# A change to a kernel

A Trainium2 kernel in raw Bass. Each change is traced through the code before it is run; then its result is given, and at the end why.

## The inputs

The reference program's inputs, by name, type and shape:

~~~text
x: float32 [8192, 128]
adj: float32 [8192, 8192]
L0_gnn_W: float32 [128, 128]
L0_gnn_B: float32 [128]
L0_ffn_gate_w: float32 [128, 16]
L0_ffn_gate_b: float32 [16]
L0_ffn_w1: float32 [16, 128, 256]
L0_ffn_b1: float32 [16, 256]
L0_ffn_w2: float32 [16, 256, 128]
L0_ffn_b2: float32 [16, 128]
L0_ffn_gamma: float32 [128]
L0_ffn_beta: float32 [128]
~~~

## The kernel

This version passes the check below. Parts that the changes do not touch are left out, as marked.

~~~python
import math
import concourse.bass as bass
from concourse import mybir
from contextlib import ExitStack
F32 = mybir.dt.float32
BF16 = mybir.dt.bfloat16
I32 = mybir.dt.int32
U32 = mybir.dt.uint32
ALU = mybir.AluOpType
ACT = mybir.ActivationFunctionType
AX = mybir.AxisListType
P = 128
# ... lines 13 to 15 left out
def gnn_moe_kernel(nc, x, adj, gnn_w, gnn_b, gate_w, gate_b, w1, b1, w2, b2, gamma, beta, out):
    N, D = x.shape
    E, _, F = w1.shape
    FT = F // P
    K = 2
    TB = 4
    ROWS = TB * P
    GROUPS = N // ROWS
# ... lines 24 to 27 left out
    PPG = CHUNKS * PAIRS
    STEPS = GROUPS * PPG
    WSLOTS = 3
    TSLOTS = 3
    X_PARTS = RING // 2
    BEHIND = 2
# ... lines 34 to 61 stand in the diff
        def sb(name, shape, dt=F32):
            return ctx.enter_context(nc.sbuf_tensor(name, shape, dt))
        def sem(name):
            return ctx.enter_context(nc.semaphore(name))
        chunk = sb("chunk", [P, RING, TB, JC])
        wT = sb("wT", [P, WSLOTS, 2 * ROWS])
        msg = sb("msg", [P, N // P, D])
        xs = sb("xs", [P, N // P, D])
        blobs = sb("blobs", [P, E, BLOB])
        gws = sb("gws", [P, E])
        wgs = sb("wgs", [P, D])
        bg_bc = sb("bg_bc", [P, D])
        gb_bc = sb("gb_bc", [P, E])
        gamma_bc = sb("gamma_bc", [P, D])
        beta_bc = sb("beta_bc", [P, D])
        ident = sb("ident", [P, P])
# ... lines 78 to 91 stand in the diff
        rstd = sb("rstd", [P, N // P])
        lnv = sb("lnv", [P, 2, TB])
# ... lines 94 to 109 left out
        share = sb("share", [P, N // P, K])
        hot = sb("hot", [P, K, TB, E])
# ... lines 112 to 114 left out
        ones16 = sb("ones16", [P, P], BF16)
        rank = sb("rank", [P, TB, E])
# ... lines 117 to 137 stand in the diff
        spent = msg[:, :, :].rearrange("p n d -> p (n d)")
# ... lines 139 to 154 stand in the diff
        acc = ctx.enter_context(nc.psum_tensor("acc", [P, ROWS], F32))
        misc = ctx.enter_context(nc.psum_tensor("misc", [P, ROWS], F32))
        first, second, third = [tp[(STEPS - i) % TSLOTS] for i in (3, 2, 1)]
        t_bank = [first[:, i * ROWS:i * ROWS + UW] for i in range(T_BANKS)]
        h_bank = [second[:, 0:FT * UW], second[:, ROWS:ROWS + FT * UW], third[:, 0:FT * UW]]
        o_bank = [third[:, ROWS:ROWS + UW], acc[:, 0:UW]]
        loaded = [sem(f"chunk_loaded{i}") for i in range(RING)]
        gate_in = sem("gate_in")
        weights_in = sem("weights_in")
# ... lines 164 to 172 left out
        turned = sem("turned")
        weighted = sem("weighted")
# ... lines 175 to 181 stand in the diff
        mv_ready = sem("mv_ready")
        lnv_ready = sem("lnv_ready")
# ... lines 184 to 189 left out
        y_stored = sem("y_stored")
        misc_full = sem("misc_full")
        misc_read = sem("misc_read")
        hot_ready = sem("hot_ready")
# ... lines 194 to 224 stand in the diff
        SETUP_MISC = 2
        def batch_of(u):
            return max(b for b in range(len(BATCHES)) if UNIT0[b] <= u)
# ... lines 228 to 234 stand in the diff
            at = (g - FIRST[b + 1] - 1) * PPG + m
# ... lines 236 to 252 stand in the diff
            return t[:, g * TB:(g + 1) * TB, :] if len(t.shape) == 3 else t[:, g * TB:(g + 1) * TB]
        @block.sync
        def _(sp):
            def load(g, c):
                sp.dma_start(chunk[:, c % RING, :, :],
                             adj_v[:, g, :, c * JC:(c + 1) * JC]).then_inc(loaded[c % RING], 16)
            sp.dma_start(wgs[:, :], gnn_w).then_inc(x_in, 16)
            sp.dma_start(bg_bc[:, :], row(gnn_b)).then_inc(x_in, 16)
            per = N // P // X_PARTS
            for c in range(RING):
                load(0, c)
# ... lines 264 to 271 stand in the diff
                            (blobs[:, :, B2:B2 + D],
                             b2.rearrange("(a e) d -> a e d", a=1).partition_broadcast(P).rearrange("p a e d -> p (a e) d")))
            def load_gate_weights():
                for dst, src in ((gws[:, :], gate_w), (gb_bc[:, :], row(gate_b)),
                                 (gamma_bc[:, :], row(gamma)), (beta_bc[:, :], row(beta))):
                    sp.dma_start(dst, src).then_inc(gate_in, 16)
            def load_expert_part(i):
                dst, src = expert_parts[i]
                with nc.allow_non_contiguous_dma(reason="the columns of the hidden bias, once"):
# ... lines 281 to 298 stand in the diff
                        break
                    sp.wait_ge(turned, (g * CHUNKS + c + 1) * PAIRS)
# ... lines 301 to 304 left out
                    if g == 1 and c % 2 == 0 and c // 2 < EXPERT_DMAS:
# ... lines 306 to 312 left out
            def load_rows(u):
                b = batch_of(u)
                if u == UNIT0[b]:
                    sp.wait_ge(table_ready, b + 1)
                    sp.wait_ge(padded, (b + 1) * E * 16)
                    sp.wait_ge(scattered, FIRST[b + 1] * KB * 16)
                    sp.wait_ge(spare_zero, len(BATCHES) * 16)
# ... lines 320 to 344 stand in the diff
                if g == GROUPS - 1:
                    sp.wait_ge(y_stored, GROUPS * 16)
                if g >= ZS:
                    sp.wait_ge(fin_ready, g - ZS + 1)
                sp.dma_start(zs[g % ZS].rearrange("p b d -> p (b d)"), y_kept[g, :, :]).then_inc(z_in[g % ZS], 16)
            def store_out(g):
# ... lines 351 to 371 stand in the diff
                sp.wait_ge(stored[i], GROUPS // FIN * 16)
        @block.gpsimd
        def _(pool):
            pool.memset(ident[:, :], 0.0).then_inc(blank, 1)
# ... lines 376 to 379 left out
            pool.wait_ge(blank, 2)
            pool.affine_select(out=ident[:, :], in_=ident[:, :], compare_op=ALU.not_equal, fill=1.0,
# ... lines 382 to 389 stand in the diff
                pool.iota(region0[:, b, :], pattern=[[REGION[b], E]], base=BASE[b], channel_multiplier=0,
                          allow_small_or_imprecise_dtypes=True).then_inc(const_ok, 1)
            pool.iota(unit_steps[:, :], pattern=[[P, max(BATCHES) * TB]], base=0, channel_multiplier=0,
# ... lines 393 to 402 stand in the diff
            def guess(g):
                pool.wait_ge(const_ok, CONSTS)
                pool.wait_ge(mv_ready, GROUPS + g + 1)
# ... lines 406 to 438 stand in the diff
            act.sem_inc(weighted, WSLOTS)
            act.wait_ge(const_ok, CONSTS)
            def slot(c):
                return chunk[:, c % RING, :, :]
            def log(g, c):
                act.wait_ge(masked, g * CHUNKS + c + 1)
                act.activation(slot(c), slot(c), ACT.Ln, bias=TINY).then_inc(logged, 1)
            def log_two(g, c):
                act.wait_ge(masked, g * CHUNKS + c + 2)
                two = chunk[:, c % RING:c % RING + 2, :, :].rearrange("p r b j -> p (r b j)")
                act.activation(two, two, ACT.Ln, bias=TINY).then_inc(logged, 2)
# ... lines 450 to 456 left out
            def guess(j, i, nth):
                act.wait_ge(mv_ready, j + 1)
                act.activation(lnv[:, i, :], mv_now[:, i, :, 1], ACT.Ln, bias=eps[:, 0:1]).then_inc(lnv_ready, 1)
                act.wait_ge(lnv_ready, nth + 1)
                act.activation(rs[:, i, :], lnv[:, i, :], ACT.Exp, scale=-0.5).then_inc(guessed, 1)
# ... lines 462 to 465 left out
            def keep_turned(j):
                act.wait_ge(misc_full, j * SETUP_MISC + 1)
                act.activation(yT[:, :], misc[:, :], ACT.Copy).then_inc(misc_read, 1)
            def guess_part(p):
# ... lines 470 to 472 left out
                act.activation(lnv_part[:, :], mv_part[:, p % 2, :, 1], ACT.Ln, bias=eps[:, 0:1]).then_inc(lnv_ready, 1)
# ... lines 474 to 501 left out
                        guess_part((c + 2) // PARTS_OF)
            def copy_rows(u):
# ... lines 504 to 519 stand in the diff
                if m == 4:
                    guess(2 * GROUPS + g, i, X_PARTS + g)
                if m == 7:
                    act.wait_ge(rs_ready, g + 1)
                    for b in range(TB):
                        ins = act.activation(zs[g % ZS][:, b, :], zs[g % ZS][:, b, :], ACT.Identity,
                                             bias=shift[:, i, b:b + 1], scale=rs[:, i, b:b + 1])
# ... lines 527 to 541 left out
        def _(dve):
            steps = [0]
            def done(ins):
                steps[0] += 1
                ins.then_inc(vec, 1)
            def need():
                dve.wait_ge(vec, steps[0])
# ... lines 549 to 553 left out
            def mask(g, c):
                dve.wait_ge(loaded[c % RING], (g * (CHUNKS // RING) + c // RING + 1) * 16)
                dve.scalar_tensor_tensor(out=slot(c), in0=slot(c), scalar=1.0, in1=slot(c),
                                         op0=ALU.is_lt, op1=ALU.mult).then_inc(masked, 1)
            def square(g, c):
                dve.wait_ge(inverted, g * CHUNKS + c + 1)
                dve.scalar_tensor_tensor(out=slot(c), in0=slot(c), scalar=2.0, in1=slot(c),
                                         op0=ALU.subtract, op1=ALU.mult).then_inc(squared, 1)
# ... lines 562 to 575 left out
            def refine_part(p):
# ... lines 577 to 581 left out
                dve.tensor_tensor(rstd[:, p * PARTS_OF * TB:(p + 1) * PARTS_OF * TB], rs_part[:, :], nt_part[:, :],
                                  ALU.mult).then_inc(normed, 1)
# ... lines 584 to 593 left out
            dve.tensor_scalar(wgs[:, :], wgs[:, :], PEAK, None, ALU.mult).then_inc(scaled, 1)
            dve.tensor_scalar(bg_bc[:, :], bg_bc[:, :], PEAK, None, ALU.mult).then_inc(scaled, 1)
# ... lines 596 to 601 left out
            dve.scalar_tensor_tensor(out=wgs[:, :], in0=misc[:, 0:D], scalar=-1.0 / D, in1=wgs[:, :],
                                     op0=ALU.mult, op1=ALU.add).then_inc(centred, 1)
# ... lines 604 to 609 left out
            def keep_messages(j):
                dve.wait_ge(misc_full, j * SETUP_MISC + 2)
                dve.wait_ge(normed, j // PARTS_OF + 1)
                for b in range(TB):
                    ins = dve.scalar_tensor_tensor(out=rows(msg, j)[:, b, :], in0=misc[:, b * D:(b + 1) * D],
# ... lines 615 to 640 left out
            def gate_slot(g, m):
                results = SETUP_MISC * GROUPS + g * MISC
                if m == 2:
                    dve.wait_ge(misc_full, results + 1)
                    dve.tensor_tensor(rows(xs, g), misc[:, :].rearrange("p (b d) -> p b d", b=TB),
                                      rows(xs, g), ALU.add).then_inc(misc_read, 1)
# ... lines 647 to 649 left out
                    row_moments(0)
                if m == 8:
# ... lines 652 to 657 stand in the diff
                                                rs[:, 0, b:b + 1], ALU.subtract, ALU.mult)
# ... lines 659 to 662 left out
                if m == 12:
                    dve.wait_ge(ln_ready, g + 1)
                    dve.tensor_tensor(rows(xs, g), rows(xs, g), beta_bc[:, :].unsqueeze(1).to_broadcast([P, TB, D]),
                                      ALU.add)
                if m == 14:
                    dve.wait_ge(misc_full, results + 3)
                    dve.tensor_tensor(logits[:, :, :], misc[:, 0:TB * E].rearrange("p (b e) -> p b e", b=TB),
                                      gb_bc[:, :].unsqueeze(1).to_broadcast([P, TB, E]), ALU.add).then_inc(misc_read, 1)
# ... lines 671 to 684 left out
                if m == 18:
                    need()
                    for k in range(K):
                        ins = dve.tensor_tensor(hot[:, k, :, :], iota_e[:, :].unsqueeze(1).to_broadcast([P, TB, E]),
                                                idxf[:, :, k:k + 1].to_broadcast([P, TB, E]), ALU.is_equal)
                    done(ins)
                if m == 19:
                    need()
                    dve.tensor_tensor(both[:, 0:TB, :], hot[:, 0, :, :], hot[:, 1, :, :], ALU.add).then_inc(hot_ready, 1)
                    link(dve.tensor_tensor(above[:, 1, :], hot[:, 0, 0, :], hot[:, 1, 0, :], ALU.add))
                    dve.wait_ge(hot_ready, 2 * g + 1)
                    for b in range(1, TB):
                        ins = dve.tensor_tensor(above[:, b + 1, :], above[:, b, :], both[:, b, :], ALU.add)
# ... lines 698 to 700 left out
                if m == 22:
                    dve.wait_ge(misc_full, results + 4)
                    done(dve.tensor_tensor(rank[:, :, :], misc[:, 0:TB * E].rearrange("p (b e) -> p b e", b=TB),
                                           nexts[:, :].unsqueeze(1).to_broadcast([P, TB, E]), ALU.add))
                if m == 23:
                    need()
                    dve.tensor_tensor(nexts[:, :], misc[:, TB * E:(TB + 1) * E], nexts[:, :], ALU.add).then_inc(misc_read, 1)
                    done(dve.tensor_tensor(picked[:, :, :, :], hot[:, :, :, :],
                                           rank[:, :, :].unsqueeze(1).to_broadcast([P, K, TB, E]), ALU.mult))
                if m == 24:
                    need()
# ... lines 712 to 718 stand in the diff
                    done(dve.tensor_scalar(dv[:, :], ed[:, :], 1.0, None, ALU.add))
                if m == 27:
                    need()
                    done(dve.reciprocal(dv[:, :], dv[:, :]))
                if m == 28:
                    need()
                    dve.tensor_copy(rows(share, g)[:, :, 0], dv[:, :])
                    done(dve.tensor_tensor(rows(share, g)[:, :, 1], ed[:, :], dv[:, :], ALU.mult))
# ... lines 727 to 733 stand in the diff
                    dve.wait_ge(misc_read, 1 + SETUP_MISC * GROUPS + FIRST[b + 1] * MISC)
                    dve.tensor_copy(ends[:, b, :], nexts[0:1, :]).then_inc(ends_ready, 1)
                    done(dve.tensor_tensor(count[:, :], nexts[:, :], first, ALU.subtract))
                if m == 1:
                    need()
                    if b + 1 < len(BATCHES):
# ... lines 740 to 746 stand in the diff
                    over = work[:, 0:E * most].rearrange("p (e k) -> p e k", e=E)
                    done(dve.reduce_sum(units_of[:, :], over, AX.X))
                if m == 3:
                    need()
                    below = work[:, 0:E * E].rearrange("p (e k) -> p e k", e=E)
                    done(dve.tensor_tensor(below, upto_e[:, :, :], units_of[:, :].unsqueeze(1).to_broadcast([P, E, E]),
                                           ALU.mult))
# ... lines 754 to 758 left out
                u_e, u_s = unit_e[:, 0:UNITS[b]], unit_s[:, 0:UNITS[b]]
                now = slice(UNIT0[b], UNIT0[b + 1])
# ... lines 761 to 770 left out
                if m == 8:
                    need()
                    done(dve.reduce_sum(u_s, many, AX.X))
                if m == 9:
                    need()
                    dve.tensor_scalar(e_tab[:, now], u_e, float(E - 1), None, ALU.min).then_inc(table_ready, 1)
                    done(dve.tensor_tensor(u_s, unit_no[:, 0:UNITS[b]], u_s, ALU.subtract))
                if m == 10:
                    need()
# ... lines 780 to 808 stand in the diff
                    dve.tensor_copy(ones16[:, :], ones[:, :]).then_inc(masks16, 1)
                    dve.wait_ge(gate_in, GATE_DMAS * 16)
                    dve.tensor_tensor(upto_e[:, :, :], iota_e[:, :].unsqueeze(2).to_broadcast([P, E, E]),
                                      iota_e[:, :].unsqueeze(1).to_broadcast([P, E, E]), ALU.is_ge)
                    done(dve.tensor_copy(nexts[:, :], region0[:, 0, :]))
# ... lines 814 to 828 left out
            experts = {}
            def fetch(u):
                b = batch_of(u)
                if u == 0:
                    dve.wait_ge(weights_in, EXPERT_DMAS * 16)
                if u == UNIT0[b]:
                    dve.wait_ge(table_ready, 2 * b + 2)
                if u == UNIT0[b] or u % AT_ONCE == 0:
                    upper = min(u // AT_ONCE * AT_ONCE + AT_ONCE, UNIT0[b + 1])
                    _, values = nc.values_load_multi_w_load_instructions(
# ... lines 839 to 867 stand in the diff
                if m == 2:
                    need()
                    dve.sem_inc(back_free, 1)
# ... lines 871 to 875 left out
                if m == 6:
                    need()
                    dve.scalar_tensor_tensor(out=shift[:, i, :], in0=mv_now[:, i, :, 0], scalar=-1.0, in1=rs[:, i, :],
                                             op0=ALU.mult, op1=ALU.mult).then_inc(rs_ready, 1)
                if m == 8:
                    dve.wait_ge(zn_ready, g + 1)
                    done(dve.tensor_tensor(z, z, gamma_bc[:, :].unsqueeze(1).to_broadcast([P, TB, D]), ALU.mult))
                if m == 9:
                    need()
                    if g >= FIN:
# ... lines 886 to 899 stand in the diff
                for g in range(GROUPS):
                    combine_slot(g, i - starts[g])
        @block.tensor
        def _(pe):
# ... lines 904 to 906 left out
            pe.matmul(misc[:, 0:D], ones[:, :], wgs[:, :], start=True, stop=True).then_inc(mean_full, 1)
# ... lines 908 to 961 left out
            for g in range(GROUPS):
                if g == 1:
                    pe.wait_ge(gate_in, GATE_DMAS * 16)
# ... lines 965 to 983 left out
            def turn_tile(u):
# ... lines 985 to 1005 stand in the diff
                    pe.wait_ge(weights_in, EXPERT_DMAS * 16)
                if u == UNIT0[b]:
                    pe.wait_ge(table_ready, 2 * b + 2)
                if u == UNIT0[b] or u % AT_ONCE == 0:
                    upper = min(u // AT_ONCE * AT_ONCE + AT_ONCE, UNIT0[b + 1])
# ... lines 1011 to 1028 stand in the diff
            turn_tile(1)
            products(GROUPS - 1, PPG - 2)
# ... lines 1031 to 1046 left out
def kernel(**inputs):
# ... lines 1048 to 1053 left out
    for name in _INS:
        a = _np.ascontiguousarray(inputs[name])
        arrays[f"in_{name}_dram"] = a
        args.append(nc.dram_tensor(f"in_{name}_dram", a.shape, _mybir.dt.from_np(a.dtype), kind="ExternalInput").ap())
    for i, (shape, dtype) in enumerate(_OUTS):
        dt = _mybir.dt.from_np(_np.dtype(dtype))
        args.append(nc.dram_tensor(f"out_{i}_dram", shape, dt, kind="ExternalOutput").ap())
# ... lines 1061 to 1064 left out
~~~

## The check

Each version is built for the chip and then run in the instruction-level simulator with its race detector on. The run must end, and the outputs must be finite and agree with the reference within bounds. A version can fail by a data race, a semaphore race, a deadlock, NaN or inf, wrong values, a read of memory that it has not written, or a refusal by the build. The simulator fills memory that was never written with NaN and refuses most reads of bytes that still belong to an earlier tile. The race detector takes semaphore waits and drains, with what follows from them, as order. Queue order serves between TensorE's matmuls and transposes, except in the row-tile case below; on another engine it does not order a compute instruction's write after an earlier compute instruction's read, whatever the distance. It also counts as data races, when nothing orders them, two engines on one PSUM bank and 32-partition quadrant, reads included; two matmuls from different row tiles of one tiling mode into one bank and quadrant; and two Pool instructions in which different Q7 cores both read or both write the same 16 partitions, the cores being counted from each operand's start partition. A wait on an engine's compute instruction covers its earlier compute instructions. Most reads of SBUF or PSUM bytes last written under another tensor's name are refused, padding included.

## Change 1, to the kernel above

~~~diff
--- before.py
+++ after.py
@@ -34,28 +34,27 @@
     PARTS_OF = GROUPS // X_PARTS
     SQUARE_LEAD, LOG_LEAD, MASK_LEAD, PAIR_LEAD = 2, 3, 4, 5
     assert PAIRS == 2 and CHUNKS % RING == 0 and RING % 2 == 0
-    BATCHES = (7, 5, 4)
-    TILES = (1, 2, 1)
-    UR = [t * P for t in TILES]
-    UW = max(UR)
+    BATCHES = (8, 5, 3)
+    UR, UW = P, P
+    WIDE = D + 1
+    DUMP = K * N
     FIRST = [sum(BATCHES[:b]) for b in range(len(BATCHES) + 1)]
     assert FIRST[-1] == GROUPS
-    REGION = [n * ROWS + u for n, u in zip(BATCHES, UR)]
-    BASE = [sum(E * r + u for r, u in zip(REGION[:b], UR)) for b in range(len(BATCHES) + 1)]
-    UNITS = [K * n * ROWS // u + E - 1 for n, u in zip(BATCHES, UR)]
+    REGION = [n * ROWS + UR for n in BATCHES]
+    BASE = [sum(E * r + UR for r in REGION[:b]) for b in range(len(BATCHES) + 1)]
+    UNITS = [K * n * ROWS // UR + E - 1 for n in BATCHES]
     UNIT0 = [sum(UNITS[:b]) for b in range(len(BATCHES) + 1)]
     NU = UNIT0[-1]
     MOST = max(UNITS)
-    PAIRS_OF = [(n + 1) // 2 for n in UNITS]
-    PAIR0 = [sum(PAIRS_OF[:b]) for b in range(len(BATCHES) + 1)]
     KB = K * TB
-    W1, B1, W2, B2 = 0, F, F + FT, F + FT + FT * D
-    SLOT, BLOB = F + FT, B2 + D
+    B1, W2, B2 = 0, FT, FT + FT * D
+    BLOB = B2 + D
     adj_v = adj.rearrange("(g b p) j -> p g b j", b=TB, p=P)
     out_v = out.rearrange("(g b p) d -> p g b d", b=TB, p=P)
     x_v = x.rearrange("(t p) d -> p t d", p=P)
-    rows_in = nc.dram_tensor("rows_in", [BASE[-1], D], F32).ap()
-    rows_out = [nc.dram_tensor(f"rows_out{b}", [n * UR[b], D], F32).ap() for b, n in enumerate(UNITS)]
+    rows_in = nc.dram_tensor("rows_in", [BASE[-1], WIDE], F32).ap()
+    by_token = nc.dram_tensor("by_token", [K * N + P, D], F32).ap()
+    by_token_v = by_token[0:K * N, :].rearrange("(g b p k) d -> p g b (k d)", b=TB, p=P, k=K)
     y_kept = nc.dram_tensor("y_kept", [GROUPS, P, TB * D], F32).ap()
     ctx = ExitStack()
     with ctx:
@@ -78,14 +77,15 @@
         ones = sb("ones", [P, P])
         before = sb("before", [P, P])
         eps = sb("eps", [P, 1])
-        zeros = sb("zeros", [P, UW // P * D])
+        pads = sb("pads", [P, WIDE])
         pool_carrier = sb("pool_carrier", [1, 3])
         iota_e = sb("iota_e", [P, E])
         upto_e = sb("upto_e", [P, E, E])
         region0 = sb("region0", [P, len(BATCHES), E])
         unit_steps = sb("unit_steps", [P, max(BATCHES) * TB])
         unit_no = sb("unit_no", [1, MOST])
-        y = sb("y", [P, TB, D])
+        y_wide = sb("y_wide", [P, K, TB, WIDE])
+        y = y_wide[:, 0, :, 0:D]
         yT = sb("yT", [P, ROWS])
         accT = yT
         stats = sb("stats", [P, TB, 6])
@@ -117,21 +117,17 @@
         picked = sb("picked", [P, K, TB, E])
         rowf = sb("rowf", [P, K, TB])
         row_now = sb("row_now", [P, K, TB], I32)
-        row_all = sb("row_all", [P, GROUPS, KB])
-        row_back = sb("row_back", [P, GROUPS, KB], I32)
         nexts = sb("nexts", [P, E])
         ends = sb("ends", [1, len(BATCHES), E], I32)
         count = sb("count", [P, E])
         units_of = sb("units_of", [P, E])
         units_to = sb("units_to", [P, E])
-        moves = sb("moves", [P, E])
-        move = sb("move", [P, max(BATCHES) * KB])
         unit_e = sb("unit_e", [1, MOST])
         unit_s = sb("unit_s", [1, MOST])
-        work = sb("work", [P, max(MOST * E, max(BATCHES) * KB * (E - 1))])
+        work = sb("work", [P, MOST * E])
         e_tab = sb("e_tab", [1, NU], I32)
         r_tab = sb("r_tab", [1, NU], I32)
-        SLOTS, RIN, RT, HT, RO, BACK, ZS, FIN = 10, 13, 4, 4, 4, 4, 3, 2
+        SLOTS, RIN, RT, HT, RO, BACK, ZS, FIN = 11, 32, 4, 4, 8, 4, 3, 2
         T_BANKS, H_BANKS, O_BANKS = 2, 3, 2
         TURN_LEAD, HIDDEN_LEAD = 4, 2
         ring = chunk[:, :, :, :].rearrange("p r b j -> p (r b j)")
@@ -139,16 +135,15 @@
         def carve(start, n, width, of=None):
             of = ring if of is None else of
             return [of[:, start + i * width:start + (i + 1) * width] for i in range(n)]
-        slots = carve(0, SLOTS, SLOT)
-        RIN_AT = SLOTS * SLOT
-        RO_AT = RIN_AT + RIN * UW
+        RO_AT = RIN * WIDE
         HALF = RING // 2 * TB * JC
-        rin = carve(RIN_AT, RIN, UW)
+        rin = carve(0, RIN, WIDE)
         rT = carve(0, RT, UW, spent)
         hT = carve(RT * UW, HT, FT * UW, spent)
-        ro = carve(RO_AT, RO, 2 * UW)
-        assert RO_AT + RO * 2 * UW <= HALF
-        back = [t.rearrange("p (k d) -> p k d", k=KB) for t in carve(HALF, BACK, KB * D)]
+        ro = carve(RO_AT, RO, D)
+        slots = carve(RO_AT + RO * D, SLOTS, F)
+        assert RO_AT + RO * D + SLOTS * F <= HALF
+        back = [t.rearrange("p (b k d) -> p b k d", b=TB, k=K) for t in carve(HALF, BACK, KB * D)]
         zs = [t.rearrange("p (b d) -> p b d", b=TB) for t in carve(HALF + BACK * KB * D, ZS, ROWS)]
         fin = [t.rearrange("p (b d) -> p b d", b=TB) for t in carve(HALF + BACK * KB * D + ZS * ROWS, FIN, ROWS)]
         tp = [ctx.enter_context(nc.psum_tensor(f"tp{i}", [P, 2 * ROWS], F32)) for i in range(TSLOTS)]
@@ -175,7 +170,7 @@
         added = sem("added")
         accT_out = sem("accT_out")
         blank = sem("blank")
-        zeros_ok = sem("zeros_ok")
+        pads_ok = sem("pads_ok")
         const_ok = sem("const_ok")
         masks16 = sem("masks16")
         vec = sem("vector_step")
@@ -194,31 +189,33 @@
         diff_ready = sem("diff_ready")
         exp_ready = sem("exp_ready")
         rows_ready = sem("rows_ready")
+        twin_in = sem("twin_in")
+        ids_ready = sem("ids_ready")
         carried = sem("carried")
         scattered = sem("scattered")
         spare_zero = sem("spare_zero")
         ends_ready = sem("ends_ready")
         padded = sem("padded")
         table_ready = sem("table_ready")
-        idx_ready = sem("idx_ready")
         rin_full = [sem(f"rin_full{i}") for i in range(RIN)]
         rin_turned = sem("rin_turned")
         rT_ready = sem("rT_ready")
-        slot_full = sem("slot_full")
+        slot_full = [sem(f"slot_full{i}") for i in range(SLOTS)]
         hid_full = sem("hid_full")
         hT_ready = sem("hT_ready")
         o_full = sem("o_full")
         ro_ready = sem("ro_ready")
-        ro_out = [sem(f"ro_out{i}") for i in range(RO)]
+        sent = [sem(f"sent{i}") for i in range(RO)]
         back_in = [sem(f"back_in{i}") for i in range(BACK)]
         back_free = sem("back_free")
         z_in = [sem(f"z_in{i}") for i in range(ZS)]
         fin_ready = sem("fin_ready")
         stored = [sem(f"stored{i}") for i in range(FIN)]
         block = ctx.enter_context(nc.Block())
-        AT_ONCE, AHEAD = 16, 7
-        GATE_DMAS, EXPERT_DMAS = 4, 4 + FT
+        AT_ONCE, AHEAD, SLOT_AHEAD = 16, 13, 9
+        GATE_DMAS, EXPERT_DMAS = 4, 3 + FT
         POOL_CONSTS = 8 + len(BATCHES)
+        GUESS_AT, SCATTER_AT = 7, 52
         CONSTS = POOL_CONSTS + 3
         MASKS16 = 2
         MISC = 4
@@ -228,7 +225,7 @@
         GATE_PACE = 2
         TABLE_AT, PADS_AT = 59, 66
         TAIL_TABLES = len(BATCHES) - 1
-        TABLE_STEPS = 17
+        TABLE_STEPS = 13
         def table_step(b, g, m):
             room = (GROUPS - FIRST[b + 1] - 1) * PPG
             stride = min(5, (room - 2) // TABLE_STEPS)
@@ -236,17 +233,16 @@
             if at in (0, 1):
                 return at
             return 1 + (at - 1) // stride if at > 0 and (at - 1) % stride == 0 else -1
-        COMBINE_WAIT, COMBINE_PACE, COMBINE_LONG = 8, 6, 11
+        COMBINE_WAIT, COMBINE_PACE, COMBINE_LONG = 12, 6, 11
         starts = []
         for b, n in enumerate(BATCHES):
             for _ in range(n):
                 at = UNIT0[b + 1] + COMBINE_WAIT
-                pace = COMBINE_PACE if starts and UR[batch_of(starts[-1])] > P else COMBINE_LONG
-                starts.append(max(at, starts[-1] + pace) if starts else at)
+                starts.append(max(at, starts[-1] + COMBINE_PACE) if starts else at)
         LAST = starts[-1] + COMBINE_LONG + 2
-        def pair_of(u):
-            b = batch_of(u)
-            return PAIR0[b] + (u - UNIT0[b]) // 2, (u - UNIT0[b]) % 2
+        def all_sent(engine, count):
+            for i in range(RO):
+                engine.wait_ge(sent[i], (count - i + RO - 1) // RO * 16)
         def row(t):
             return t.rearrange("(a d) -> a d", a=1).partition_broadcast(P)
         def rows(t, g):
@@ -264,8 +260,7 @@
                 if c % 2 == 0:
                     part = slice(c // 2 * per, (c // 2 + 1) * per)
                     sp.dma_start(xs[:, part, :], x_v[:, part, :]).then_inc(x_part[c // 2], 16)
-            expert_parts = ((blobs[:, :, W1:W1 + F], w1.rearrange("e h f -> h e f")),
-                            (blobs[:, :, W2:W2 + D], w2[:, 0:P, :].rearrange("e f h -> f e h")),
+            expert_parts = ((blobs[:, :, W2:W2 + D], w2[:, 0:P, :].rearrange("e f h -> f e h")),
                             (blobs[:, :, W2 + D:W2 + 2 * D], w2[:, P:2 * P, :].rearrange("e f h -> f e h")),
                             *[(blobs[:, :, B1 + t:B1 + t + 1], b1[:, t * P:(t + 1) * P].rearrange("e p -> p e").unsqueeze(2))
                               for t in range(FT)],
@@ -281,18 +276,18 @@
                     sp.dma_start(dst, src).then_inc(weights_in, 16)
             def store_y(g):
                 sp.wait_ge(ln_ready, g + 1)
-                sp.dma_start(y_kept[g, :, :], y[:, :, :].rearrange("p b d -> p (b d)")).then_inc(y_stored, 16)
+                sp.dma_start(y_wide[:, 1, :, 0:D], y[:, :, :]).then_inc(twin_in, 16)
+                sp.dma_start(y_kept[g, :, :].rearrange("p (b d) -> p b d", b=TB), y[:, :, :]).then_inc(y_stored, 16)
             region_ends, unit_rows = {}, {}
             def pad(b, e):
                 if e == 0:
                     sp.wait_ge(ends_ready, b + 1)
-                    sp.wait_ge(zeros_ok, 2)
+                    sp.wait_ge(pads_ok, 3)
                     _, values = nc.values_load_multi_w_load_instructions(
-                        ends[0:1, b, :], engines=[mybir.EngineType.SP], min_val=0, max_val=BASE[-1] - UW,
+                        ends[0:1, b, :], engines=[mybir.EngineType.SP], min_val=0, max_val=BASE[-1] - UR,
                         skip_runtime_bounds_check_because="a region's start plus the rows counted in it")
                     region_ends.update(zip(range(E), values))
-                sp.dma_start(rows_in[bass.ds(region_ends[e], UR[b]), :].rearrange("(p t) d -> p (t d)", t=TILES[b]),
-                             zeros[:, 0:UR[b]]).then_inc(padded, 16)
+                sp.dma_start(rows_in[bass.ds(region_ends[e], UR), :], pads[:, :]).then_inc(padded, 16)
             for g in range(GROUPS):
                 for c in range(CHUNKS):
                     if g == GROUPS - 1 and c + RING >= CHUNKS:
@@ -320,25 +315,34 @@
                 if u == UNIT0[b] or u % AT_ONCE == 0:
                     upper = min(u // AT_ONCE * AT_ONCE + AT_ONCE, UNIT0[b + 1])
                     _, values = nc.values_load_multi_w_load_instructions(
-                        r_tab[0:1, u:upper], engines=[mybir.EngineType.SP], min_val=0, max_val=BASE[-1] - UW,
+                        r_tab[0:1, u:upper], engines=[mybir.EngineType.SP], min_val=0, max_val=BASE[-1] - UR,
                         skip_runtime_bounds_check_because="the table is clamped to the batch's last rows")
                     unit_rows.update(zip(range(u, upper), values))
                 if u >= RIN:
                     sp.wait_ge(rin_turned, u - RIN + 1)
-                sp.dma_start(rin[u % RIN][:, 0:UR[b]],
-                             rows_in[bass.ds(unit_rows[u], UR[b]), :].rearrange("(p t) d -> p (t d)", t=TILES[b])
-                             ).then_inc(rin_full[u % RIN], 16)
-            def store_rows(u):
+                    sp.wait_ge(sent[(u - RIN) % RO], ((u - RIN) // RO + 1) * 16)
+                sp.dma_start(rin[u % RIN], rows_in[bass.ds(unit_rows[u], UR), :]).then_inc(rin_full[u % RIN], 16)
+            first_layers = {}
+            def load_slot(u):
                 b = batch_of(u)
-                q, half = pair_of(u)
-                if half == 0 and u + 1 < UNIT0[b + 1]:
-                    return
-                sp.wait_ge(ro_ready, u + 1)
-                n = (half + 1) * UR[b]
-                at = (u - half - UNIT0[b]) * UR[b]
-                sp.dma_start(rows_out[b][at:at + n, :].rearrange("(a p t) d -> p a t d", p=P, t=TILES[b]),
-                             ro[q % RO][:, 0:n].rearrange("p (a t d) -> p a t d", a=half + 1, t=TILES[b])
-                             ).then_inc(ro_out[q % RO], 16)
+                if u == UNIT0[b]:
+                    sp.wait_ge(table_ready, 2 * b + 2)
+                if u == UNIT0[b] or u % AT_ONCE == 0:
+                    upper = min(u // AT_ONCE * AT_ONCE + AT_ONCE, UNIT0[b + 1])
+                    _, values = nc.values_load_multi_w_load_instructions(
+                        e_tab[0:1, u:upper], engines=[mybir.EngineType.SP], min_val=0, max_val=E - 1,
+                        skip_runtime_bounds_check_because="a count of experts, clamped to the last one")
+                    first_layers.update(zip(range(u, upper), values))
+                if u >= SLOTS:
+                    sp.wait_ge(hid_full, u - SLOTS + 1)
+                sp.dma_start(slots[u % SLOTS], w1[bass.ds(first_layers[u], 1), :, :].rearrange("a h f -> (a h) f")).then_inc(slot_full[u % SLOTS], 16)
+            def load_back(g):
+                b = max(b for b in range(len(BATCHES)) if FIRST[b] <= g)
+                if g == FIRST[b]:
+                    all_sent(sp, UNIT0[b + 1])
+                if g >= BACK:
+                    sp.wait_ge(back_free, g - BACK + 1)
+                sp.dma_start(back[g % BACK].rearrange("p b k d -> p b (k d)"), by_token_v[:, g, :, :]).then_inc(back_in[g % BACK], 16)
             def load_z(g):
                 if g == 0:
                     sp.wait_ge(y_stored, (GROUPS - 1) * 16)
@@ -351,21 +355,24 @@
                 sp.wait_ge(fin_ready, g + 1)
                 sp.dma_start(out_v[:, g, :, :], fin[g % FIN]).then_inc(stored[g % FIN], 16)
             sp.wait_ge(turned, (GROUPS - 1) * PPG + PPG - RING // 2 * PAIRS)
-            for u in range(RIN):
+            for u in range(AHEAD):
                 load_rows(u)
+            for u in range(SLOT_AHEAD):
+                load_slot(u)
             sp.wait_ge(turned, STEPS)
             for i in range(LAST + 2):
-                if 1 <= i <= NU:
-                    store_rows(i - 1)
-                if i + RIN < NU:
-                    load_rows(i + RIN)
+                if i + AHEAD < NU:
+                    load_rows(i + AHEAD)
+                if i + SLOT_AHEAD < NU:
+                    load_slot(i + SLOT_AHEAD)
                 if i == 11 * GATE_PACE:
                     store_y(GROUPS - 1)
                 if 0 <= i - PADS_AT < E:
                     pad(len(BATCHES) - 1, i - PADS_AT)
                 for g in range(GROUPS):
-                    if i == starts[g] - COMBINE_PACE:
+                    if i == starts[g] - 1:
                         load_z(g)
+                        load_back(g)
                     if i == starts[g] + COMBINE_LONG + 1:
                         store_out(g)
             for i in range(FIN):
@@ -382,8 +389,9 @@
                                base=0, pattern=[[-1, P]], channel_multiplier=1).then_inc(const_ok, 1)
             pool.affine_select(out=before[:, :], in_=before[:, :], compare_op=ALU.is_gt, fill=0.0,
                                base=0, pattern=[[1, P]], channel_multiplier=-1).then_inc(const_ok, 1)
-            pool.memset(zeros[:, :], 0.0).then_inc(zeros_ok, 1)
-            pool.memset(pool_carrier[:, :], 0.0).then_inc(zeros_ok, 1)
+            pool.memset(pads[:, 0:D], 0.0).then_inc(pads_ok, 1)
+            pool.iota(pads[:, D:WIDE].bitcast(I32), pattern=[[1, 1]], base=DUMP, channel_multiplier=1).then_inc(pads_ok, 1)
+            pool.memset(pool_carrier[:, :], 0.0).then_inc(pads_ok, 1)
             pool.iota(iota_e[:, :], pattern=[[1, E]], base=0, channel_multiplier=0,
                       allow_small_or_imprecise_dtypes=True).then_inc(const_ok, 1)
             for b in range(len(BATCHES)):
@@ -393,10 +401,9 @@
                       allow_small_or_imprecise_dtypes=True).then_inc(const_ok, 1)
             pool.iota(unit_no[:, :], pattern=[[1, MOST]], base=0, channel_multiplier=0,
                       allow_small_or_imprecise_dtypes=True).then_inc(const_ok, 1)
-            pool.wait_ge(zeros_ok, 2)
+            pool.wait_ge(pads_ok, 3)
             for b in range(len(BATCHES)):
-                pool.dma_start(rows_in[BASE[b + 1] - UR[b]:BASE[b + 1], :].rearrange("(p t) d -> p (t d)", t=TILES[b]),
-                               zeros[:, 0:UR[b]]).then_inc(spare_zero, 16)
+                pool.dma_start(rows_in[BASE[b + 1] - UR:BASE[b + 1], :], pads[:, :]).then_inc(spare_zero, 16)
             def carry():
                 pool.tensor_tensor(pool_carrier[0:1, 0:1], pool_carrier[0:1, 1:2], pool_carrier[0:1, 2:3],
                                    ALU.mult).then_inc(carried, 1)
@@ -406,33 +413,39 @@
                 pool.tensor_scalar(spread[:, :], mv_now[:, 0, :, 1], EPS, None, ALU.add).then_inc(spread_ready, 1)
                 pool.wait_ge(spread_ready, g + 1)
                 pool.tensor_tensor(rs[:, 0, :], spread[:, :], minus_half[:, :], ALU.pow).then_inc(guessed, 1)
-            for g in range(GROUPS):
-                guess(g)
+            def name_rows(g):
+                pool.wait_ge(scattered, g * KB * 16)
+                for k in range(K):
+                    pool.iota(y_wide[:, k, :, D].bitcast(I32), pattern=[[K * P, TB]], base=g * K * ROWS + k,
+                              channel_multiplier=K).then_inc(ids_ready, 1)
+            def scatter(g):
                 if g:
                     pool.wait_ge(carried, g)
                 pool.wait_ge(rows_ready, g + 1)
+                pool.wait_ge(twin_in, (g + 1) * 16)
+                pool.wait_ge(ids_ready, (g + 1) * K)
                 carry()
                 for k in range(K):
                     for b in range(TB):
                         pool.indirect_dma_start(
                             rows_in, bass.IndirectOffsetOnAxis(row_now[:, k, b:b + 1].bitcast(U32), 0),
-                            y[:, b, :], None).then_inc(scattered, 16)
-            def results_there(b):
-                for i in range(RO):
-                    pool.wait_ge(ro_out[i], (PAIR0[b + 1] - i + RO - 1) // RO * 16)
-            for b, n in enumerate(BATCHES):
-                for g in range(FIRST[b], FIRST[b + 1]):
-                    pool.wait_ge(carried, GROUPS + g)
-                    if g == FIRST[b]:
-                        results_there(b)
-                        pool.wait_ge(idx_ready, b + 1)
-                    if g >= BACK:
-                        pool.wait_ge(back_free, g - BACK + 1)
-                    carry()
-                    for kb in range(KB):
-                        pool.indirect_dma_start(
-                            back[g % BACK][:, kb, :], None, rows_out[b],
-                            bass.IndirectOffsetOnAxis(row_back[:, g, kb:kb + 1].bitcast(U32), 0)).then_inc(back_in[g % BACK], 16)
+                            y_wide[:, k, b, :], None).then_inc(scattered, 16)
+            def send(u):
+                pool.wait_ge(ro_ready, u + 1)
+                pool.indirect_dma_start(
+                    by_token, bass.IndirectOffsetOnAxis(rin[u % RIN][:, D:WIDE].bitcast(U32), 0),
+                    ro[u % RO], None).then_inc(sent[u % RO], 16)
+            for g in range(GROUPS - 1):
+                guess(g)
+                name_rows(g)
+                scatter(g)
+            for u in range(NU):
+                if u == GUESS_AT:
+                    guess(GROUPS - 1)
+                    name_rows(GROUPS - 1)
+                if u == SCATTER_AT:
+                    scatter(GROUPS - 1)
+                send(u)
         @block.scalar
         def _(act):
             act.preload_act_table_set("natural_log_exp_and_others")
@@ -504,16 +517,26 @@
                 act.wait_ge(rin_turned, u + 1)
                 if u >= RT:
                     act.wait_ge(hid_full, u - RT + 1)
-                n = UR[batch_of(u)]
-                act.activation(rT[u % RT][:, 0:n], t_bank[u % T_BANKS][:, 0:n], ACT.Copy).then_inc(rT_ready, 1)
+                act.activation(rT[u % RT], t_bank[u % T_BANKS], ACT.Copy).then_inc(rT_ready, 1)
+            hidden_biases = {}
             def relu_hidden(u):
+                b = batch_of(u)
+                if u == 0:
+                    act.wait_ge(weights_in, EXPERT_DMAS * 16)
+                if u == UNIT0[b]:
+                    act.wait_ge(table_ready, 2 * b + 2)
+                if u == UNIT0[b] or u % AT_ONCE == 0:
+                    upper = min(u // AT_ONCE * AT_ONCE + AT_ONCE, UNIT0[b + 1])
+                    _, values = nc.values_load_multi_w_load_instructions(
+                        e_tab[0:1, u:upper], engines=[mybir.EngineType.Activation], min_val=0, max_val=E - 1,
+                        skip_runtime_bounds_check_because="a count of experts, clamped to the last one")
+                    hidden_biases.update(zip(range(u, upper), values))
                 act.wait_ge(hid_full, u + 1)
                 if u >= HT:
                     act.wait_ge(o_full, u - HT + 1)
-                n = UR[batch_of(u)]
                 for t in range(FT):
-                    ins = act.activation(hT[u % HT][:, t * n:(t + 1) * n], h_bank[u % H_BANKS][:, t * n:(t + 1) * n],
-                                         ACT.Relu, bias=slots[u % SLOTS][:, B1 + t:B1 + t + 1])
+                    ins = act.activation(hT[u % HT][:, t * UR:(t + 1) * UR], h_bank[u % H_BANKS][:, t * UR:(t + 1) * UR], ACT.Relu,
+                                         bias=blobs[:, bass.ds(hidden_biases[u], 1), B1 + t:B1 + t + 1].rearrange("p a f -> p (a f)"))
                 ins.then_inc(hT_ready, 1)
             def combine_slot(g, m):
                 i = g % 2
@@ -652,6 +675,7 @@
                     refine(X_PARTS + g, 0, rs[:, 0, :])
                     need()
                     dve.wait_ge(scattered, g * KB * 16)
+                    dve.wait_ge(twin_in, g * 16)
                     dve.wait_ge(y_stored, g * 16)
                     for b in range(TB):
                         ins = dve.tensor_scalar(y[:, b, :], rows(xs, g)[:, b, :], mv_now[:, 0, b, 0:1],
@@ -712,7 +736,6 @@
                     done(dve.reduce_sum(rowf[:, :, :], picked[:, :, :, :], AX.X))
                 if m == 25:
                     need()
-                    done(dve.tensor_copy(row_all[:, g, :], rowf[:, :, :].rearrange("p k b -> p (k b)")))
                     dve.tensor_copy(row_now[:, :, :], rowf[:, :, :]).then_inc(rows_ready, 1)
                 if m == 26:
                     dve.wait_ge(exp_ready, g + 1)
@@ -727,7 +750,7 @@
                 if m == 29:
                     need()
             def table_slot(b, m):
-                n, most = BATCHES[b], BATCHES[b] * ROWS // UR[b]
+                n, most = BATCHES[b], BATCHES[b] * ROWS // UR
                 first = region0[:, b, :]
                 if m == 0:
                     need()
@@ -740,7 +763,7 @@
                         done(dve.tensor_copy(nexts[:, :], region0[:, b + 1, :]))
                     over = work[:, 0:E * most].rearrange("p (e k) -> p e k", e=E)
                     done(dve.tensor_tensor(over, count[:, :].unsqueeze(2).to_broadcast([P, E, most]),
-                                           unit_steps[:, 0:n * TB:TILES[b]].unsqueeze(1).to_broadcast([P, E, most]),
+                                           unit_steps[:, 0:n * TB].unsqueeze(1).to_broadcast([P, E, most]),
                                            ALU.is_gt))
                 if m == 2:
                     need()
@@ -780,29 +803,10 @@
                     done(dve.tensor_scalar(u_e, u_e, float(REGION[b]), float(BASE[b]), ALU.mult, ALU.add))
                 if m == 11:
                     need()
-                    done(dve.scalar_tensor_tensor(out=u_s, in0=u_s, scalar=float(UR[b]), in1=u_e, op0=ALU.mult, op1=ALU.add))
+                    done(dve.scalar_tensor_tensor(out=u_s, in0=u_s, scalar=float(UR), in1=u_e, op0=ALU.mult, op1=ALU.add))
                 if m == 12:
                     need()
-                    dve.tensor_scalar(r_tab[:, now], u_s, float(BASE[b + 1] - UR[b]), None, ALU.min).then_inc(table_ready, 1)
-                    done(dve.tensor_scalar(moves[:, :], units_of[:, :], float(UR[b]), -float(REGION[b]), ALU.mult, ALU.add))
-                wide = [P, n * KB, E - 1]
-                moved = work[:, 0:n * KB * (E - 1)].rearrange("p (r e) -> p r e", e=E - 1)
-                flat = row_all[:, FIRST[b]:FIRST[b + 1], :].rearrange("p g k -> p (g k)")
-                if m == 13:
-                    need()
-                    done(dve.tensor_tensor(moved, flat.unsqueeze(2).to_broadcast(wide),
-                                           first[:, 1:E].unsqueeze(1).to_broadcast(wide), ALU.is_ge))
-                if m == 14:
-                    need()
-                    done(dve.tensor_tensor(moved, moved, moves[:, 0:E - 1].unsqueeze(1).to_broadcast(wide), ALU.mult))
-                if m == 15:
-                    need()
-                    done(dve.reduce_sum(move[:, 0:n * KB], moved, AX.X))
-                if m == 16:
-                    need()
-                    dve.scalar_tensor_tensor(out=row_back[:, FIRST[b]:FIRST[b + 1], :].rearrange("p g k -> p (g k)"),
-                                             in0=flat, scalar=-float(BASE[b]), in1=move[:, 0:n * KB],
-                                             op0=ALU.add, op1=ALU.add).then_inc(idx_ready, 1)
+                    dve.tensor_scalar(r_tab[:, now], u_s, float(BASE[b + 1] - UR), None, ALU.min).then_inc(table_ready, 1)
             for g in range(GROUPS):
                 if g == 1:
                     dve.tensor_copy(before16[:, :], before[:, :]).then_inc(masks16, 1)
@@ -839,29 +843,23 @@
                         e_tab[0:1, u:upper], engines=[mybir.EngineType.DVE], min_val=0, max_val=E - 1,
                         skip_runtime_bounds_check_because="a count of experts, clamped to the last one")
                     experts.update(zip(range(u, upper), values))
-                if u >= SLOTS:
-                    dve.wait_ge(hT_ready, u - SLOTS + 1)
-                dve.tensor_copy(slots[u % SLOTS], blobs[:, bass.ds(experts[u], 1), 0:SLOT].rearrange("p a f -> p (a f)")).then_inc(slot_full, 1)
             def add_bias(u):
                 dve.wait_ge(o_full, u + 1)
-                q, half = pair_of(u)
-                if q >= RO and half == 0:
-                    dve.wait_ge(ro_out[q % RO], q // RO * 16)
-                n, t = UR[batch_of(u)], TILES[batch_of(u)]
-                dve.tensor_tensor(ro[q % RO][:, half * n:(half + 1) * n].rearrange("p (t d) -> p t d", t=t),
-                                  o_bank[u % O_BANKS][:, 0:n].rearrange("p (t d) -> p t d", t=t),
-                                  blobs[:, bass.ds(experts[u], 1), B2:B2 + D].to_broadcast([P, t, D]),
+                if u >= RO:
+                    dve.wait_ge(sent[u % RO], u // RO * 16)
+                dve.tensor_tensor(ro[u % RO], o_bank[u % O_BANKS],
+                                  blobs[:, bass.ds(experts[u], 1), B2:B2 + D].rearrange("p a d -> p (a d)"),
                                   ALU.add).then_inc(ro_ready, 1)
             def combine_slot(g, m):
                 i, z = g % 2, zs[g % ZS]
                 if m == 0:
                     dve.wait_ge(z_in[g % ZS], (g // ZS + 1) * 16)
-                    dve.wait_ge(back_in[g % BACK], (g // BACK + 1) * KB * 16)
+                    dve.wait_ge(back_in[g % BACK], (g // BACK + 1) * 16)
                 if m in (0, 1):
                     if m == 1:
                         need()
                     for b in range(TB):
-                        ins = dve.scalar_tensor_tensor(out=z[:, b, :], in0=back[g % BACK][:, m * TB + b, :],
+                        ins = dve.scalar_tensor_tensor(out=z[:, b, :], in0=back[g % BACK][:, b, m, :],
                                                        scalar=rows(share, g)[:, b, m:m + 1], in1=z[:, b, :],
                                                        op0=ALU.mult, op1=ALU.add)
                     done(ins)
@@ -886,14 +884,13 @@
                         dve.wait_ge(stored[g % FIN], g // FIN * 16)
                     dve.tensor_tensor(fin[g % FIN], z, rows(xs, g), ALU.add).then_inc(fin_ready, 1)
             dve.wait_ge(turned, (GROUPS - 1) * PPG + PPG - RING // 2 * PAIRS)
-            for u in range(AHEAD):
-                fetch(u)
+            fetch(0)
             gate_sum(GROUPS - 1)
             for i in range(LAST):
                 if 1 <= i <= NU:
                     add_bias(i - 1)
-                if i + AHEAD < NU:
-                    fetch(i + AHEAD)
+                if 1 <= i < NU:
+                    fetch(i)
                 if i % GATE_PACE == 0:
                     gate_slot(GROUPS - 1, i // GATE_PACE)
                 table_slot(len(BATCHES) - 1, i - TABLE_AT)
@@ -985,21 +982,17 @@
                 pe.wait_ge(rin_full[u % RIN], (u // RIN + 1) * 16)
                 if u >= T_BANKS:
                     pe.wait_ge(rT_ready, u - T_BANKS + 1)
-                for t in range(TILES[batch_of(u)]):
-                    ins = pe.transpose(t_bank[u % T_BANKS][:, t * P:(t + 1) * P], rin[u % RIN][:, t * D:(t + 1) * D], ident[:, :])
-                ins.then_inc(rin_turned, 1)
+                pe.transpose(t_bank[u % T_BANKS], rin[u % RIN][:, 0:D], ident[:, :]).then_inc(rin_turned, 1)
+            layers = {}
             def hidden(u):
-                pe.wait_ge(slot_full, u + 1)
+                pe.wait_ge(slot_full[u % SLOTS], (u // SLOTS + 1) * 16)
                 pe.wait_ge(rT_ready, u + 1)
                 if u >= H_BANKS:
                     pe.wait_ge(hT_ready, u - H_BANKS + 1)
-                n = UR[batch_of(u)]
                 for t in range(FT):
-                    ins = pe.matmul(h_bank[u % H_BANKS][:, t * n:(t + 1) * n],
-                                    slots[u % SLOTS][:, W1 + t * P:W1 + (t + 1) * P], rT[u % RT][:, 0:n],
-                                    start=True, stop=True)
+                    ins = pe.matmul(h_bank[u % H_BANKS][:, t * UR:(t + 1) * UR],
+                                    slots[u % SLOTS][:, t * P:(t + 1) * P], rT[u % RT], start=True, stop=True)
                 ins.then_inc(hid_full, 1)
-            second_layers = {}
             def output(u):
                 b = batch_of(u)
                 if u == 0:
@@ -1011,18 +1004,16 @@
                     _, values = nc.values_load_multi_w_load_instructions(
                         e_tab[0:1, u:upper], engines=[mybir.EngineType.PE], min_val=0, max_val=E - 1,
                         skip_runtime_bounds_check_because="a count of experts, clamped to the last one")
-                    second_layers.update(zip(range(u, upper), values))
+                    layers.update(zip(range(u, upper), values))
                 pe.wait_ge(hT_ready, u + 1)
                 if u >= O_BANKS:
                     pe.wait_ge(ro_ready, u - O_BANKS + 1)
                 elif u == 1:
                     pe.wait_ge(accT_out, GROUPS)
-                n = UR[batch_of(u)]
-                for r in range(0, n, P):
-                    for t in range(FT):
-                        ins = pe.matmul(o_bank[u % O_BANKS][:, r:r + D], hT[u % HT][:, t * n + r:t * n + r + P],
-                                        blobs[:, bass.ds(second_layers[u], 1), W2 + t * D:W2 + (t + 1) * D].rearrange("p a d -> p (a d)"),
-                                        start=(t == 0), stop=(t == FT - 1))
+                for t in range(FT):
+                    ins = pe.matmul(o_bank[u % O_BANKS], hT[u % HT][:, t * UR:(t + 1) * UR],
+                                    blobs[:, bass.ds(layers[u], 1), W2 + t * D:W2 + (t + 1) * D].rearrange("p a d -> p (a d)"),
+                                    start=(t == 0), stop=(t == FT - 1))
                 ins.then_inc(o_full, 1)
             assert BEHIND == 2 and T_BANKS == 2 and TURN_LEAD == 4 and HIDDEN_LEAD == 2
             turn_tile(0)
~~~

### Trace

1. Hunks, in order.
- Batches (8,5,3), `UR=UW=128`, `WIDE=D+1`, `DUMP=2N`; `rows_out` becomes `by_token`; `blobs` loses W1.
- `zeros` becomes `pads`; `y` is a view of `y_wide`; the `row_all`, `row_back`, `moves` and `move` buffers go.
- The ring is recarved: 32 `rin`, 8 `ro`, 11 `slots`; `back` becomes 4-D.
- New semaphores: `twin_in`, `ids_ready`, `slot_full[i]`, `sent[i]`.
- New leads and pacing, `TABLE_STEPS=13`, `all_sent`.
- SP: twin copy, `pad`, `load_slot`, `load_back`; `store_rows` goes.
- Pool: pad ids, `name_rows`, `scatter`, `send`; the gathers go.
- ACT: bias from `blobs` at a register offset.
- DVE: `twin_in` wait, table steps 13–16 and the slot copy go, `add_bias` waits on `sent`.
- PE: one transpose per unit, per-slot waits.

2. Sizes. The batches sum to `GROUPS=16`, so N=8192. `o_bank` of width 128 is added to a D-wide bias, so D=128. Two W2 parts give FT=2, F=256. The new carve is 32·129+8·128+11·256=7968 words. The passing carve was 10·258+13·256+4·512=7956. `RING` and `JC` are left out; as `HALF` is a multiple of 4, only values 7956–7964 would break the assert. `expert_parts` has 2+2+1=5=`3+FT` entries. In `work`, `over` needs E·32 ≤ E·(63+E).

3. Ids. The iota gives g·1024+b·256+2p+k, which is the `(g b p k)` row of `by_token_v`. For g=0,b=0,p=0,k=1 it is 1; for g=15,b=3,p=127,k=1 it is 16383=2N−1. The combine reads `[:, b, m, :]` with `share[..., m]`, which matches. Pad ids are 16384..16511, inside the K·N+P rows. As raw bits these are small patterns, not NaN, and PE transposes only `[:, 0:D]`.

4. `y_wide`. Can the twin copy of group g overwrite rows that scatter g−1 still reads? `store_y` waits `ln_ready ≥ g+1`, which by its use at `m == 12` follows DVE's `m == 8` step with `wait_ge(scattered, g*KB*16)`; the increment itself is left out. DVE's next write of `y` waits `twin_in ≥ g·16`. `name_rows` writes column D after `scattered ≥ g·128`, and `scatter` waits `twin_in ≥ (g+1)·16` and `ids_ready ≥ 2(g+1)`. Every byte of a scattered 129-word row is written first. Both iotas start at partition 0, so each 16-partition block stays with one Q7 core.

5. Slot reuse. `rin[u%32]` is read by PE and by `send(u)`. `load_rows(32)` waits `rin_turned ≥ 1` and `sent[0] ≥ 16`, covering both readers. `add_bias(8)` waits `sent[0] ≥ 16` before rewriting `ro[0]`. `load_slot(11)` waits `hid_full ≥ 1`, and `hidden(11)` waits `slot_full[0] ≥ 32`. The index column read by `send(u)` is ordered through `rin_full`, `rin_turned`, `rT_ready`, `hid_full`, `hT_ready`, `o_full`, `ro_ready`. Each `sent[i]` has one DMA in flight, since send u+8 follows DVE's wait on send u, so the waited values are unambiguous.

6. Removed waits. `load_rows` waits `table_ready ≥ b+1`, whereas `r_tab` of batch b is signalled at 2b+2. Did `store_rows`' wait on `ro_ready` cover this? Batch 2's `r_tab` is written at DVE trip 59+12=71, and `add_bias(71)` comes at trip 72. `UNIT0[2]=102+2E`, so `load_rows` waits on send 70+2E, which waited `ro_ready ≥ 71+2E ≥ 72`. That orders the table read. Batch 1: room 64, stride 62//13=4, step 12 at 45, inside group 15; `load_rows(63+E)` waits on send 31+E, later than DVE's main loop. Dropping `done` at `m == 25` and `m == 12` is safe, as later `need()` waits cover earlier DVE instructions.

7. Deadlock? Pool blocks at u=7 on `mv_ready`, produced before DVE's `m == 8` at trip 16. It is produced at trip 6, and before trip 16 DVE needs at most send 6 (`add_bias(14)`), already issued. Pool blocks at u=52 on `rows_ready`, produced at trip 50 after `add_bias(49)`, which needs send 41. `twin_in=256` comes from SP trip 22, with rows loaded to 35 and slots to 31. `load_back` at trip `starts−1` needs sends below `UNIT0[b+1]`, twelve units behind. `store_out(g−2)` is issued at SP trip `starts[g]` or earlier, before DVE needs it at `starts[g]+9`. The PE and ACT tail loops are left out; the printed lines show no cycle.

8. New operands. `send` is an indirect DMA on Pool, which the Trainium skill, DMA: Bandwidth & Descriptors, gives as the engine for that pattern; `load_slot` and the twin copy are uncast fp32 copies on SP. All offsets are whole fp32 words. On an ACT bias at a register offset, and on SP holding `unit_rows` and `first_layers` together, the Trainium skill does not say.

9. Who writes the dump rows? `pad` puts ids `DUMP+0..127` at each region's end. An expert's last unit that is not exactly full carries ids `DUMP+0, DUMP+1, …`. They are unique inside one DMA, but every such unit starts at `DUMP+0`. Units beyond the used count are clamped to `BASE[b+1]-UR`, the spare rows that Pool filled from `pads`, so each of them scatters to all 128 dump rows.

10. Is send u′ ordered after send u? `send` waits only `ro_ready ≥ u′+1`. `add_bias(u′)` has waited on sends up to u′−8, and `load_rows(u′)` on send u′−32. Pool itself never waits on `sent`. Sends less than 8 units apart are therefore unordered. The Trainium skill, DMA: Bandwidth & Descriptors, states that DMAs on one queue are not ordered by it and that only the completion semaphore gives order.

11. Do two dump writers fall within 8 units? Batch 0 has 63+E units for 8192 rows. If two or more units are spare, they are adjacent and both write rows 16384..16511. If fewer are spare, nearly every expert ends in a partial unit, and the last such unit lies next to any single spare one. Batch 2 has 23+E units for 3072 rows: with padding of (E−1)·128 rows in all, at least E−1 units carry dump ids, each including an overlap at low ids. With E ≥ 5, at least four such units lie in 23+E positions; for E=8, seven among 31 positions force a gap of at most 5. Two unordered writes to row `DUMP+0` of `by_token` follow on any routing. In the passing version pad results went to distinct `rows_out` rows, so this overlap is new.

12. Reads of `by_token`. `load_back` follows `all_sent` and reads only rows below 2N, each written once by its token's send. Dump rows are never read, so the values would agree with the reference.

13. Weighing. Ids, slot reuse, semaphore counts and progress close on printed lines. The unordered DRAM writes to the dump rows are expected from the expert phase, probably already in batch 0. A build refusal over registers or the dynamic bias would come earlier but nothing printed establishes it. The forecast is a data race on `by_token`.

Verdict before the run: it fails with a data race (chance of passing: 24 in 100).

### Result

The version failed with a data race.

~~~text
RaceCondition: Single-core race (core 0)
WRITE(by_token) without proper synchronization with prior op WRITE(by_token) that updates sent3 to 16, but this WRITE only waited on sent3 >= 0. Both are SDMA packets (numbered per (queue, engine) ring, over the whole run, in the order their producers registered them): prior is packet #126 on SWDGE queue 0 (qPoolDynamic) engine 1; current is packet #130 on SWDGE queue 0 (qPoolDynamic) engine 9: different SDMA engines of one queue, and nothing but a waited semaphore orders packets across engines. Remedy: wait the earlier DMA's semaphore before issuing the later one, or keep every packet of one  [cut]
Prior Instruction I-4584 :  PL DMACopy out=[dt.float32@by_token_set:[[128, 16512], [1, 128]]] in=[dt.float32@chunk_set+4512:[[16384, 128], [1, 128]], dt.uint32@chunk_set+515:[[16384, 128], [1, 1]], R[Pool_last_index_4582]] queue=qPoolDynamic mode=Copy oob_is_err=True cce_op=AluOpType.bypass single_packet=False ant_dge_precooked=False  update:S[sent3]+=16
Current Instruction I-4608 :  PL DMACopy out=[dt.float32@by_token_set:[[128, 16512], [1, 128]]] in=[dt.float32@chunk_set+5024:[[16384, 128], [1, 128]], dt.uint32@chunk_set+1031:[[16384, 128], [1, 1]], R[Pool_last_index_4606]] queue=qPoolDynamic mode=Copy oob_is_err=True cce_op=AluOpType.bypass single_packet=False ant_dge_precooked=False  update:S[sent7]+=16
~~~

## Trying a fix

Steps 9 to 11 found this. `sent3` and `sent7`, with columns 515 and 1031, identify sends 3 and 7, both naming dump rows inside the eight-unit window; the message's remedy is cut. Dump rows must differ per `ro` slot, which keeps sends overlapping where chained waits would serialize them.

~~~diff
--- before.py
+++ after.py
@@ -38,5 +38,5 @@
     UR, UW = P, P
     WIDE = D + 1
-    DUMP = K * N
+    DUMP, DUMPS = K * N, 8
     FIRST = [sum(BATCHES[:b]) for b in range(len(BATCHES) + 1)]
     assert FIRST[-1] == GROUPS
@@ -54,5 +54,5 @@
     x_v = x.rearrange("(t p) d -> p t d", p=P)
     rows_in = nc.dram_tensor("rows_in", [BASE[-1], WIDE], F32).ap()
-    by_token = nc.dram_tensor("by_token", [K * N + P, D], F32).ap()
+    by_token = nc.dram_tensor("by_token", [K * N + DUMPS * P, D], F32).ap()
     by_token_v = by_token[0:K * N, :].rearrange("(g b p k) d -> p g b (k d)", b=TB, p=P, k=K)
     y_kept = nc.dram_tensor("y_kept", [GROUPS, P, TB * D], F32).ap()
@@ -79,4 +79,6 @@
         eps = sb("eps", [P, 1])
         pads = sb("pads", [P, WIDE])
+        dump_rows = sb("dump_rows", [P, DUMPS], I32)
+        send_rows = sb("send_rows", [P, DUMPS], I32)
         pool_carrier = sb("pool_carrier", [1, 3])
         iota_e = sb("iota_e", [P, E])
@@ -128,5 +130,5 @@
         e_tab = sb("e_tab", [1, NU], I32)
         r_tab = sb("r_tab", [1, NU], I32)
-        SLOTS, RIN, RT, HT, RO, BACK, ZS, FIN = 11, 32, 4, 4, 8, 4, 3, 2
+        SLOTS, RIN, RT, HT, RO, BACK, ZS, FIN = 11, 32, 4, 4, DUMPS, 4, 3, 2
         T_BANKS, H_BANKS, O_BANKS = 2, 3, 2
         TURN_LEAD, HIDDEN_LEAD = 4, 2
@@ -283,5 +285,5 @@
                 if e == 0:
                     sp.wait_ge(ends_ready, b + 1)
-                    sp.wait_ge(pads_ok, 3)
+                    sp.wait_ge(pads_ok, 4)
                     _, values = nc.values_load_multi_w_load_instructions(
                         ends[0:1, b, :], engines=[mybir.EngineType.SP], min_val=0, max_val=BASE[-1] - UR,
@@ -391,5 +393,7 @@
                                base=0, pattern=[[1, P]], channel_multiplier=-1).then_inc(const_ok, 1)
             pool.memset(pads[:, 0:D], 0.0).then_inc(pads_ok, 1)
-            pool.iota(pads[:, D:WIDE].bitcast(I32), pattern=[[1, 1]], base=DUMP, channel_multiplier=1).then_inc(pads_ok, 1)
+            pool.iota(pads[:, D:WIDE].bitcast(I32), pattern=[[1, 1]], base=DUMP + (DUMPS - 1) * P,
+                      channel_multiplier=1).then_inc(pads_ok, 1)
+            pool.iota(dump_rows[:, :], pattern=[[P, DUMPS]], base=DUMP, channel_multiplier=1).then_inc(pads_ok, 1)
             pool.memset(pool_carrier[:, :], 0.0).then_inc(pads_ok, 1)
             pool.iota(iota_e[:, :], pattern=[[1, E]], base=0, channel_multiplier=0,
@@ -402,5 +406,5 @@
             pool.iota(unit_no[:, :], pattern=[[1, MOST]], base=0, channel_multiplier=0,
                       allow_small_or_imprecise_dtypes=True).then_inc(const_ok, 1)
-            pool.wait_ge(pads_ok, 3)
+            pool.wait_ge(pads_ok, 4)
             for b in range(len(BATCHES)):
                 pool.dma_start(rows_in[BASE[b + 1] - UR:BASE[b + 1], :], pads[:, :]).then_inc(spare_zero, 16)
@@ -434,5 +438,5 @@
                 pool.wait_ge(ro_ready, u + 1)
                 pool.indirect_dma_start(
-                    by_token, bass.IndirectOffsetOnAxis(rin[u % RIN][:, D:WIDE].bitcast(U32), 0),
+                    by_token, bass.IndirectOffsetOnAxis(send_rows[:, u % RO:u % RO + 1].bitcast(U32), 0),
                     ro[u % RO], None).then_inc(sent[u % RO], 16)
             for g in range(GROUPS - 1):
@@ -848,4 +852,8 @@
                 if u >= RO:
                     dve.wait_ge(sent[u % RO], u // RO * 16)
+                if u == 0:
+                    dve.wait_ge(pads_ok, 4)
+                dve.tensor_tensor(send_rows[:, u % RO:u % RO + 1], rin[u % RIN][:, D:WIDE].bitcast(I32),
+                                  dump_rows[:, u % RO:u % RO + 1], ALU.min)
                 dve.tensor_tensor(ro[u % RO], o_bank[u % O_BANKS],
                                   blobs[:, bass.ds(experts[u], 1), B2:B2 + D].rearrange("p a d -> p (a d)"),
~~~

The problem is the pad ids, and there is a catch: pad rows start at any partition p, with ids from 17280 upward. They must stay at or above the slot's dump row. An id at partition p of a partial unit can be smaller than `DUMP + 7 * P + p`, so in slot 7 it stays unclamped, still inside slot 7's block and unique. Slots 0 to 6 clamp fully. Ids below 16384 pass unchanged and are exact in fp32. `ro_ready` and `sent` order the new column; a later hidden fault remains the main risk. Chance of passing: 77 in 100.

The patched version passed the check.

The run confirms that per-slot dump rows end the race, in the simulator only; it was not run on a chip. For the check this is a cure: no wait between sends was added. It gives up 7·128 more rows of `by_token`, two small tiles and one DVE operation per unit. The forecast's "must stay at or above the slot's dump row" is false: distinct rows inside the slot's block suffice. The raised `pads_ok` waits were not tested alone.

## Why change 1 failed

The rule comes from the Trainium skill, DMA: Bandwidth & Descriptors: a waited completion semaphore orders the writes of two DMAs, and placing both on one queue is no substitute. Before the change no such wait was needed, because results of pad rows went to disjoint ranges of `rows_out`. On a chip no harm to the result follows (not run): `by_token_v` covers only `by_token[0:K * N, :]`, so dump rows are never read.

On a chip. Only the checker objects to this; by the code and the pages no harm to the result on a chip follows (not run).

The trace in hindsight. Steps 9 and 10 hold and decided it. Step 6 is false in "waits on send 70+2E … orders the table read": the `r_tab` load precedes that wait in `load_rows`; an earlier wait that covers it is the previous unit's, on send 69+2E (batch 1: 30+E, not 31+E). The closure holds. Step 11's "lies next to any single spare one" is false when the last expert fills its units exactly. "Room 64" and the `ln_ready` increment rested on left-out lines. The message gives 16384 ring words, so `HALF` = 8192 ≥ 7968, and places the race in batch 0. The patched version's pass settles the build, register-offset bias and deadlock doubts for the simulator only.

To carry over. When padding rows of an indirect scatter are sent to shared dump rows, check whether two DMAs in flight together can name the same row: ids unique within one DMA do not suffice, and a slot-reuse wait orders only sends at least a full ring apart.
